# Doubling the adjacency piece width, halving the raw and transposed rings, and refitting the per-block epilogue schedule

A Trainium2 kernel in raw Bass, reviewed for correctness before it was run.

## The reference

~~~python
import numpy as np
import jax
import jax.numpy as jnp
def _softmax(x, axis=-1):
    return jax.nn.softmax(x, axis=axis)
def _gelu(x):
    return jax.nn.gelu(x, approximate=True)
def _silu(x):
    return jax.nn.silu(x)
def _sigmoid(x):
    return jax.nn.sigmoid(x)
def _layernorm(x, axis=-1, eps=1e-05):
    m = jnp.mean(x, axis=axis, keepdims=True)
    v = jnp.var(x, axis=axis, keepdims=True)
    return (x - m) / jnp.sqrt(v + eps)
def _scatter_add(tgt, idx, src, axis=0):
    return tgt.at[idx].add(src)
def _segment_sum(src, seg, n):
    return jax.ops.segment_sum(src, seg, n)
kernel_name = 'mk_adj_resnorm_d1_adj_r2_2981d6'
def setup_inputs(seed: int=0):
    np.random.seed(seed)
    _w = jnp.asarray
    def _rec_inputs():
        import jax
        import jax.numpy as jnp
        _gk = jax.random.key(seed)
        x = -0.000929 + 1 * jax.random.normal(jax.random.fold_in(_gk, 1), (8192, 64), jnp.float32)
        _w = (1.0 + jnp.arange(8192, dtype=jnp.float32)) ** (-0.5)
        _w = _w / _w.mean()
        _pij = jnp.clip(0.00195312 * _w[:, None] * _w[None, :], 0.0, 1.0)
        _a = jax.random.uniform(jax.random.fold_in(_gk, 2), (8192, 8192)) < _pij
        _a = jnp.logical_or(_a, jnp.eye(8192, dtype=bool))
        _af = _a.astype(jnp.float32)
        _af = _af * jax.random.uniform(jax.random.fold_in(_gk, 3), (8192, 8192), jnp.float32, 0.05, 1)
        adj = _af
        return (x, adj)
    x, adj = _rec_inputs()
    def _L0_gnn_setup():
        import jax, jax.numpy as jnp
        import numpy as np
        N = 8192
        F_IN = 64
        F_OUT = 64
        key = jax.random.key(seed)
        k1, k2, k3 = jax.random.split(key, 3)
        inp = jax.random.normal(k1, (N, F_IN), dtype=jnp.float32)
        adj = jax.random.uniform(k2, (N, N), dtype=jnp.float32)
        limit = np.sqrt(6.0 / (F_IN + F_OUT)).astype(np.float32)
        W = jax.random.uniform(k3, (F_IN, F_OUT), dtype=jnp.float32, minval=-limit, maxval=limit)
        b = jnp.zeros((F_OUT,), dtype=jnp.float32)
        return {'input': inp, 'adj': adj, 'W': W, 'b': b}
    _L0_gnn_all = _L0_gnn_setup()
    _L0_gnn_in = {k: v for k, v in _L0_gnn_all.items() if k in ('W', 'b')}
    del _L0_gnn_all
    return {'x': x, 'adj': adj, 'L0_gnn_W': _L0_gnn_in['W'], 'L0_gnn_b': _L0_gnn_in['b']}
def reference(x, adj, L0_gnn_W, L0_gnn_b):
    import jax
    import jax.numpy as jnp
    def _L0_gnn_ref(input, adj, W, b):
        import jax, jax.numpy as jnp
        import numpy as np
        N = 8192
        F_IN = 64
        F_OUT = 64
        h = input @ W
        out = adj @ h + b
        return out
    x = _layernorm(x + _L0_gnn_ref(x, adj, L0_gnn_W, L0_gnn_b), axis=-1)
    return x
_drawn_inputs = setup_inputs
def setup_inputs(seed=0):
    import zlib
    import numpy as np
    out = dict(_drawn_inputs(seed))
    spreads = {'L0_gnn_b': (0.0, 0.1)}
    factors = {}
    for name, (base, spread) in spreads.items():
        noise = np.random.default_rng([zlib.crc32(name.encode()), seed]).standard_normal(out[name].shape)
        drawn = base * np.exp(spread * noise) if base else spread * noise
        out[name] = jnp.asarray(drawn.astype(out[name].dtype))
    for name, factor in factors.items():
        out[name] = (out[name] * factor).astype(out[name].dtype)
    return out
~~~

## The kernel before

This version passed the check below.

~~~python
import concourse.bass as bass
from concourse import mybir
from contextlib import ExitStack
def gnn_residual_layernorm(nc: bass.Bass, x: bass.AP, adj: bass.AP, w: bass.AP, bias: bass.AP, out: bass.AP):
    fp32 = mybir.dt.float32
    ALU = mybir.AluOpType
    ACT = mybir.ActivationFunctionType
    P = 128
    SQ = 32
    NQ = P // SQ
    N, F = x.shape
    QUAD = N // NQ
    CHUNKS = QUAD // SQ
    ROWS = 512
    BLOCKS = N // ROWS
    SUB = ROWS // SQ
    TILES = ROWS // P
    WIDTH = 256
    PIECES = QUAD // WIDTH
    CPP = WIDTH // SQ
    CPT = CPP // 2
    RAW = 4
    TRN = 4
    PAIRS = CHUNKS // 2
    GROUP = 4
    GROUPS = PAIRS // GROUP
    EPS = 1e-5
    assert PIECES % RAW == 0 and PIECES % TRN == 0 and CHUNKS * F * 4 == CPP * ROWS * 4
    ctx = ExitStack()
    with ctx:
        def sb(name, shape):
            return ctx.enter_context(nc.sbuf_tensor(name, shape, fp32))
        def pb(name, shape):
            return ctx.enter_context(nc.psum_tensor(name, shape, fp32))
        def sem(name):
            return ctx.enter_context(nc.semaphore(name))
        raw = sb("raw", [P, RAW, SUB, WIDTH])
        trn = sb("trn", [P, TRN, CPP, SUB, SQ])
        h = sb("h", [P, CHUNKS, F])
        x_chunks = trn[:, TRN - 1, :, :, :].rearrange("p c s q -> p (c s q)")
        x_rows = sb("x_rows", [P, BLOCKS, TILES * F])
        x_t = sb("x_t", [P, 2, GROUP * P])
        w2 = sb("w2", [P, F])
        bias_all = sb("bias_all", [P, TILES, F])
        ident = sb("ident", [P, P])
        fold = sb("fold", [P, F])
        sum_t = sb("sum_t", [P, 2, ROWS])
        y = sb("y", [P, TILES, F])
        centred = sb("centred", [P, TILES, F])
        normed = sb("normed", [P, 2, TILES, F])
        stats = sb("stats", [P, TILES, 6])
        moments = sb("moments", [P, TILES, 2])
        var_eps = sb("var_eps", [P, TILES])
        rstd = sb("rstd", [P, TILES])
        minus_half = sb("minus_half", [P, TILES])
        eps = sb("eps", [P, TILES])
        acc = [pb(f"acc{i}", [P, ROWS]) for i in range(2)]
        rows_ps = pb("rows_ps", [P, TILES, F])
        xt_ps = acc
        h_ps = [[pb(f"h_ps{g}{e}", [P, GROUP * F]) for e in range(2)] for g in range(2)]
        x_landed = sem("x_landed")
        w_landed = sem("w_landed")
        bias_landed = sem("bias_landed")
        rows_landed = sem("rows_landed")
        piece_landed = [sem(f"piece_landed{i}") for i in range(RAW)]
        consts_zeroed = sem("consts_zeroed")
        consts_ready = sem("consts_ready")
        bias_added = sem("bias_added")
        x_transposed = sem("x_transposed")
        x_t_ready = sem("x_t_ready")
        h_done = sem("h_done")
        h_ready = sem("h_ready")
        half_ready = sem("half_ready")
        piece_used = sem("piece_used")
        sum_ready = sem("sum_ready")
        rows_ready = sem("rows_ready")
        y_ready = sem("y_ready")
        moments_ready = sem("moments_ready")
        var_eps_ready = sem("var_eps_ready")
        rstd_ready = sem("rstd_ready")
        centred_ready = sem("centred_ready")
        normed_ready = sem("normed_ready")
        stored = [sem(f"stored{i}") for i in range(2)]
        adj_v = adj.rearrange("(b s q) (a k w) -> b a k q s w", s=SUB, q=SQ, a=NQ, k=PIECES)
        x_v = x.rearrange("(a c r) k -> a r c k", a=NQ, r=SQ)
        x_rows_v = x.rearrange("(b p t) k -> p b (t k)", b=BLOCKS, t=TILES)
        out_v = out.rearrange("(b p t) k -> b p t k", b=BLOCKS, t=TILES)
        block = ctx.enter_context(nc.Block())
        def over_blocks(engine, body):
            for parity in range(2):
                body(parity, parity, True)
            with nc.Fori(1, BLOCKS // 2, 1, engines=[engine]) as i:
                for parity in range(2):
                    body(i * 2 + parity, parity, False)
        def load_quadrants(eng, b, k, first, quadrants):
            if not (first and k < RAW):
                eng.wait_ge(half_ready, (b * PIECES + k - RAW + 1) * 2)
            for a in quadrants:
                eng.dma_start(raw[a * SQ:(a + 1) * SQ, k % RAW, :, :], adj_v[b, a, k]).then_inc(
                    piece_landed[k % RAW], 16)
        @block.sync
        def _(sp):
            for a in range(NQ):
                sp.dma_start(x_chunks[a * SQ:(a + 1) * SQ, :].rearrange("p (c k) -> p c k", k=F),
                             x_v[a]).then_inc(x_landed, 16)
            def body(b, parity, peeled):
                first = peeled and parity == 0
                for k in range(PIECES):
                    load_quadrants(sp, b, k, first, (0, 1))
            over_blocks(mybir.EngineType.SP, body)
        @block.scalar
        def _(act):
            def keep_h(g):
                act.wait_ge(h_done, g + 1)
                for e in range(2):
                    last = nc.scalar.copy(
                        h[:, :, :].rearrange("p (g n e) f -> p g e n f", e=2, n=GROUP)[:, g, e],
                        h_ps[g % 2][e][:, :].rearrange("p (n f) -> p n f", f=F))
                last.then_inc(h_ready, 1)
            act.dma_start(w2[0:F, :], w).then_inc(w_landed, 16)
            act.dma_start(w2[F:2 * F, :], w).then_inc(w_landed, 16)
            for k in range(RAW):
                load_quadrants(act, 0, k, True, (2, 3))
            for g in range(GROUPS):
                act.wait_ge(x_transposed, g + 1)
                if g >= 2:
                    act.wait_ge(h_done, g - 1)
                nc.scalar.copy(x_t[:, g % 2, :], xt_ps[g % 2][:, :]).then_inc(x_t_ready, 1)
                if g >= 1:
                    keep_h(g - 1)
            keep_h(GROUPS - 1)
            def body(b, parity, peeled):
                first = peeled and parity == 0
                for k in range(PIECES):
                    if not (first and k < RAW):
                        load_quadrants(act, b, k, first, (2, 3))
                    if k == 6 and not first:
                        evacuate(b - 1, 1 - parity)
            def evacuate(b, parity):
                act.wait_ge(piece_used, (b + 1) * PIECES)
                nc.scalar.copy(sum_t[:, parity, :], acc[parity][:, :]).then_inc(sum_ready, 1)
            over_blocks(mybir.EngineType.Activation, body)
            evacuate(BLOCKS - 1, 1)
        @block.tensor
        def _(pe):
            pe.wait_ge(consts_ready, 1)
            pe.wait_ge(x_landed, 16 * NQ)
            pe.wait_ge(w_landed, 32)
            def h_group(g):
                pe.wait_ge(x_t_ready, g + 1)
                if g >= 2:
                    pe.wait_ge(h_ready, g - 1)
                for n in range(GROUP):
                    for e in range(2):
                        last = nc.tensor.matmul(h_ps[g % 2][e][:, n * F:(n + 1) * F],
                                                x_t[e * F:(e + 1) * F, g % 2, n * P:(n + 1) * P],
                                                w2[e * F:(e + 1) * F, :], start=True, stop=True)
                last.then_inc(h_done, 1)
            for g in range(GROUPS):
                if g >= 2:
                    pe.wait_ge(x_t_ready, g - 1)
                for n in range(GROUP):
                    at = (g * GROUP + n) * 2 * F
                    last = nc.tensor.transpose(xt_ps[g % 2][:, n * P:(n + 1) * P],
                                               x_chunks[:, at:at + 2 * F], ident[:, :])
                last.then_inc(x_transposed, 1)
                if g >= 1:
                    h_group(g - 1)
            h_group(GROUPS - 1)
            def body(b, parity, peeled):
                first = peeled and parity == 0
                for k in range(PIECES):
                    if first:
                        pe.wait_ge(h_ready, GROUPS)
                    if k == 0 and not peeled:
                        pe.wait_ge(sum_ready, b - 1)
                    for half in range(2):
                        pe.wait_ge(half_ready, (b * PIECES + k) * 2 + half + 1)
                        for c in range(CPT):
                            cc = half * CPT + c
                            chunk = k * CPP + cc
                            e = chunk % 2
                            last = nc.tensor.matmul(
                                acc[parity][e * F:(e + 1) * F, :], h[:, chunk, :],
                                trn[:, k % TRN, cc, :, :].rearrange("p s q -> p (s q)"),
                                start=(chunk < 2), stop=(chunk >= CHUNKS - 2))
                    last.then_inc(piece_used, 1)
                    if k == 3 and not first:
                        to_rows(b - 1, 1 - parity, peeled)
            def to_rows(b, parity, zeroth):
                pe.wait_ge(sum_ready, b + 1)
                if not zeroth:
                    pe.wait_ge(y_ready, b)
                for t in range(TILES):
                    last = nc.tensor.matmul(rows_ps[:, t, :],
                                            sum_t[:, parity, :].rearrange("m (p t) -> m t p", t=TILES)[:, t, :],
                                            fold[:, :], start=True, stop=True)
                last.then_inc(rows_ready, 1)
            over_blocks(mybir.EngineType.PE, body)
            to_rows(BLOCKS - 1, 1, False)
        @block.vector
        def _(dve):
            def add_rows(b, zeroth):
                if not zeroth:
                    dve.wait_ge(centred_ready, b)
                dve.wait_ge(rows_ready, b + 1)
                nc.vector.tensor_tensor(y[:, :, :].rearrange("p t f -> p (t f)"),
                                        rows_ps[:, :, :].rearrange("p t f -> p (t f)"),
                                        x_rows[:, b, :], ALU.add).then_inc(y_ready, 1)
            def row_stats(b):
                dve.wait_ge(y_ready, b + 1)
                for t in range(TILES):
                    nc.vector.bn_stats(stats[:, t, :], y[:, t, :])
            def row_moments(b):
                dve.drain()
                for t in range(TILES):
                    last = nc.vector.bn_aggr(moments[:, t, :], stats[:, t, :])
                last.then_inc(moments_ready, 1)
            def body(b, parity, peeled):
                first = peeled and parity == 0
                for k in range(PIECES):
                    if first and k < RAW:
                        dve.wait_ge(piece_landed[k % RAW], 16 * NQ)
                    else:
                        dve.wait_ge(piece_landed[k % RAW], (b * (PIECES // RAW) + k // RAW + 1) * 16 * NQ)
                    if first and k == TRN - 1:
                        dve.wait_ge(x_transposed, GROUPS)
                    if not (first and k < TRN):
                        dve.wait_ge(piece_used, b * PIECES + k - TRN + 1)
                    for half in range(2):
                        c = half * CPT
                        nc.vector.transpose(
                            trn[:, k % TRN, c:c + CPT, :, :],
                            raw[:, k % RAW, :, c * SQ:(c + CPT) * SQ].rearrange("p s (c r) -> p c s r", r=SQ),
                        ).then_inc(half_ready, 1)
                    if not first:
                        if k == 4:
                            if peeled:
                                dve.wait_ge(bias_added, 1)
                            add_rows(b - 1, peeled)
                        elif k == 5:
                            row_stats(b - 1)
                        elif k == 6:
                            row_moments(b - 1)
            over_blocks(mybir.EngineType.DVE, body)
            add_rows(BLOCKS - 1, False)
            row_stats(BLOCKS - 1)
            row_moments(BLOCKS - 1)
        @block.gpsimd
        def _(pool):
            pool.memset(ident[:, :], 0.0).then_inc(consts_zeroed, 1)
            pool.memset(fold[:, :], 0.0).then_inc(consts_zeroed, 1)
            pool.memset(minus_half[:, :], -0.5).then_inc(consts_zeroed, 1)
            pool.memset(eps[:, :], EPS).then_inc(consts_zeroed, 1)
            pool.wait_ge(consts_zeroed, 4)
            pool.affine_select(out=ident[:, :], in_=ident[:, :], compare_op=ALU.not_equal, fill=1.0,
                               base=0, pattern=[[-1, P]], channel_multiplier=1).then_inc(consts_zeroed, 1)
            pool.affine_select(out=fold[:, :], in_=fold[:, :], compare_op=ALU.not_equal, fill=1.0,
                               base=0, pattern=[[-1, F]], channel_multiplier=1).then_inc(consts_zeroed, 1)
            pool.wait_ge(consts_zeroed, 6)
            pool.affine_select(out=fold[:, :], in_=fold[:, :], compare_op=ALU.not_equal, fill=1.0,
                               base=-F, pattern=[[-1, F]], channel_multiplier=1).then_inc(consts_ready, 1)
            pool.dma_start(bias_all[:, :, :], bias.rearrange("(a b f) -> a b f", a=1, b=1).to_broadcast([P, TILES, F])
                           ).then_inc(bias_landed, 16)
            pool.dma_start(x_rows[:, :, :], x_rows_v).then_inc(rows_landed, 16)
            pool.wait_ge(bias_landed, 16)
            pool.wait_ge(rows_landed, 16)
            for b in range(BLOCKS):
                last = pool.tensor_tensor(x_rows[:, b, :], x_rows[:, b, :],
                                          bias_all[:, :, :].rearrange("p t f -> p (t f)"), ALU.add)
            last.then_inc(bias_added, 1)
            def normalise(b, parity, first):
                pool.wait_ge(moments_ready, b + 1)
                pool.tensor_tensor(var_eps[:, :], moments[:, :, 1], eps[:, :],
                                   ALU.add).then_inc(var_eps_ready, 1)
                pool.wait_ge(var_eps_ready, b + 1)
                pool.tensor_tensor(rstd[:, :], var_eps[:, :], minus_half[:, :],
                                   ALU.pow).then_inc(rstd_ready, 1)
                pool.wait_ge(rstd_ready, b + 1)
                if not first:
                    pool.wait_ge(stored[parity], (b // 2) * 16)
                pool.tensor_tensor(centred[:, :, :], y[:, :, :],
                                   moments[:, :, 0:1].to_broadcast([P, TILES, F]),
                                   ALU.subtract).then_inc(centred_ready, 1)
                pool.wait_ge(centred_ready, b + 1)
                pool.tensor_tensor(normed[:, parity, :, :], centred[:, :, :],
                                   rstd[:, :].rearrange("p (t a) -> p t a", a=1).to_broadcast([P, TILES, F]),
                                   ALU.mult).then_inc(normed_ready, 1)
                pool.wait_ge(normed_ready, b + 1)
                pool.dma_start(out_v[b], normed[:, parity, :, :]).then_inc(stored[parity], 16)
            normalise(0, 0, True)
            normalise(1, 1, True)
            with nc.Fori(1, BLOCKS // 2, 1, engines=[mybir.EngineType.Pool]) as i:
                for parity in range(2):
                    normalise(i * 2 + parity, parity, False)
            for parity in range(2):
                pool.wait_ge(stored[parity], BLOCKS // 2 * 16)
_INS = ['x', 'adj', 'L0_gnn_W', 'L0_gnn_b']
_OUTS = [((8192, 64), 'float32')]
def kernel(**inputs):
    import numpy as _np
    import concourse.bacc as _bacc
    from concourse import mybir as _mybir
    from concourse.bass_utils import run_bass_kernel_spmd as _run
    nc = _bacc.Bacc("TRN2", target_bir_lowering=False, num_devices=1)
    arrays, args = {}, []
    for name in _INS:
        a = _np.ascontiguousarray(inputs[name])
        arrays[f"in_{name}_dram"] = a
        args.append(nc.dram_tensor(f"in_{name}_dram", a.shape, _mybir.dt.from_np(a.dtype), kind="ExternalInput").ap())
    for i, (shape, dtype) in enumerate(_OUTS):
        dt = _mybir.dt.from_np(_np.dtype(dtype))
        args.append(nc.dram_tensor(f"out_{i}_dram", shape, dt, kind="ExternalOutput").ap())
    gnn_residual_layernorm(nc, *args)
    r = _run(nc, [arrays], core_ids=[0])
    return r.results[0]["out_0_dram"]
~~~

## The change

The change streams the adjacency matrix in pieces 512 columns wide instead of 256, so each DMA run is 2 KiB and each VectorE transpose covers twice the data. Ring depths `RAW` and `TRN` drop from 4 to 2 to keep the SBUF footprint the same. The x staging area becomes the first half of the last transposed slot. With four pieces per block instead of eight, the evacuation, row transpose, residual add and aggregation of the layernorm statistics of the previous block move to earlier piece indices.

~~~diff
--- before.py
+++ after.py
@@ -14,19 +14,19 @@
     ROWS = 512
     BLOCKS = N // ROWS
     SUB = ROWS // SQ
     TILES = ROWS // P
-    WIDTH = 256
+    WIDTH = 512
     PIECES = QUAD // WIDTH
     CPP = WIDTH // SQ
     CPT = CPP // 2
-    RAW = 4
-    TRN = 4
+    RAW = 2
+    TRN = 2
     PAIRS = CHUNKS // 2
     GROUP = 4
     GROUPS = PAIRS // GROUP
     EPS = 1e-5
-    assert PIECES % RAW == 0 and PIECES % TRN == 0 and CHUNKS * F * 4 == CPP * ROWS * 4
+    assert PIECES % RAW == 0 and PIECES % TRN == 0
     ctx = ExitStack()
     with ctx:
         def sb(name, shape):
             return ctx.enter_context(nc.sbuf_tensor(name, shape, fp32))
@@ -36,9 +36,9 @@
             return ctx.enter_context(nc.semaphore(name))
         raw = sb("raw", [P, RAW, SUB, WIDTH])
         trn = sb("trn", [P, TRN, CPP, SUB, SQ])
         h = sb("h", [P, CHUNKS, F])
-        x_chunks = trn[:, TRN - 1, :, :, :].rearrange("p c s q -> p (c s q)")
+        x_chunks = trn[:, TRN - 1, :, :, :].rearrange("p c s q -> p (c s q)")[:, 0:CHUNKS * F]
         x_rows = sb("x_rows", [P, BLOCKS, TILES * F])
         x_t = sb("x_t", [P, 2, GROUP * P])
         w2 = sb("w2", [P, F])
         bias_all = sb("bias_all", [P, TILES, F])
@@ -133,9 +133,9 @@
                 first = peeled and parity == 0
                 for k in range(PIECES):
                     if not (first and k < RAW):
                         load_quadrants(act, b, k, first, (2, 3))
-                    if k == 6 and not first:
+                    if k == 2 and not first:
                         evacuate(b - 1, 1 - parity)
             def evacuate(b, parity):
                 act.wait_ge(piece_used, (b + 1) * PIECES)
                 nc.scalar.copy(sum_t[:, parity, :], acc[parity][:, :]).then_inc(sum_ready, 1)
@@ -184,9 +184,9 @@
                                 acc[parity][e * F:(e + 1) * F, :], h[:, chunk, :],
                                 trn[:, k % TRN, cc, :, :].rearrange("p s q -> p (s q)"),
                                 start=(chunk < 2), stop=(chunk >= CHUNKS - 2))
                     last.then_inc(piece_used, 1)
-                    if k == 3 and not first:
+                    if k == 2 and not first:
                         to_rows(b - 1, 1 - parity, peeled)
             def to_rows(b, parity, zeroth):
                 pe.wait_ge(sum_ready, b + 1)
                 if not zeroth:
@@ -233,15 +233,15 @@
                             trn[:, k % TRN, c:c + CPT, :, :],
                             raw[:, k % RAW, :, c * SQ:(c + CPT) * SQ].rearrange("p s (c r) -> p c s r", r=SQ),
                         ).then_inc(half_ready, 1)
                     if not first:
-                        if k == 4:
+                        if k == 3:
                             if peeled:
                                 dve.wait_ge(bias_added, 1)
                             add_rows(b - 1, peeled)
                         elif k == 5:
                             row_stats(b - 1)
-                        elif k == 6:
+                        elif k == 2:
                             row_moments(b - 1)
             over_blocks(mybir.EngineType.DVE, body)
             add_rows(BLOCKS - 1, False)
             row_stats(BLOCKS - 1)
~~~

## The check

The check is the build for the chip, then a run in the instruction-level simulator with its race detector on. The run must end, and the outputs must be finite and agree with the reference within bounds. The ways it can end:

A. it passes
B. a data race: two accesses to the same memory (SBUF, PSUM or DRAM) that nothing orders, a PSUM bank conflict among them
C. a semaphore race: a wait that different increments can meet, or an increment or clear that is not ordered with a wait and can change what the wait sees
D. deadlock or hang: instructions wait on each other for ever, whether the build finds the cycle, the simulator stops, or the run times out
E. NaN or inf turns up in an output or on the way
F. wrong values: finite, but they differ from the reference by more than the check allows
G. a read of memory that was never written or still holds another tile's data, or an access out of bounds
H. the build refuses the kernel: no space, an operand or instruction that the hardware rules do not allow, or a check of the builder such as low-precision accumulation
I. the chip stops the program with an error

## The review, before the run

The constants become `PIECES = 2048/512 = 4`, `CPP = 16`, `CPT = 8` and `RAW = TRN = 2`. Every `for k in range(PIECES)` loop now runs over 0..3.

**Checked and found safe**
- Space: `raw` is 2·16·512·4 = 64 KiB per partition and `trn` is 64 KiB, both as before.
- `x_chunks` takes 4096 of the 8192 elements of `trn` slot 1. VectorE waits `x_transposed >= GROUPS` at `k == TRN - 1`, which is slot 1's first write.
- `raw` reuse: the load of piece n waits `half_ready >= (n-1)*2`, so piece n-2 is fully transposed. Both loading queues use this wait.
- `trn` reuse: the transpose of piece n waits `piece_used >= n-1`, so the matmuls on piece n-2 are done.
- `piece_landed`: each slot gains 64 per piece, and the threshold `(b*2 + k//2 + 1)*64` matches. A slot's next load cannot start before the previous one was consumed.
- ScalarE issues load (b,2) before `evacuate(b-1)`. TensorE therefore reaches its own `k == 2`, and `to_rows` gets `sum_ready`. No cycle there.
- `sum_t`: `to_rows(b-2)` precedes block b's matmuls in TensorE order, and `evacuate(b)` waits for all of block b's pieces.
- `rows_ps`: `to_rows` waits for the preceding `y_ready`, and `add_rows` waits `rows_ready`.
- Counts: `moments_ready` rises 15 times in the blocks and once in the tail. `rows_ready` and `y_ready` also reach 16. No wait is left unmet.

**The least trustworthy place: the VectorE epilogue**

The branches are now `if k == 3: add_rows`, `elif k == 5: row_stats(b - 1)` and `elif k == 2: row_moments(b - 1)`. Since `range(PIECES)` is 0..3, `k == 5` never occurs. `row_stats` runs only once, in the tail for block 15.

`row_moments` has also moved ahead of `add_rows`. The dependency is add, then statistics, then aggregation. The code now aggregates at k=2 and adds at k=3.

Trace b=1, the first block with an epilogue:
- At k=2, `row_moments(0)` drains and runs `bn_aggr(moments[:, t, :], stats[:, t, :])`. No instruction has written `stats`, and it has its own allocation. The simulator's fill makes it NaN, so `moments` becomes NaN.
- `moments_ready` reaches 1 and GpSimd starts `normalise(0)`. It computes `var_eps`, `rstd` and `centred` from NaN moments. It also reads `y`, whose first write is `add_rows(0)` at k=3, after two transposes of 4096 elements per partition.
- The stored rows of block 0 would be NaN. Blocks 1 to 14 have the same defect; only the tail block gets real statistics.

The reordering also breaks the handshake on `y` and `moments`:
- `moments_ready` used to imply that `y` was complete. Now the GpSimd read of `y` in `normalise(0)` and the VectorE write in `add_rows(0)` have no ordering.
- `row_moments(1)` at b=2 can overwrite `moments` without waiting for `normalise(0)`, because the `centred_ready` wait sits in the later `add_rows(1)`.

These are real races, but the conflicting access in each comes after the first `bn_aggr`. `add_rows(0)` follows it by a whole piece of transposes. A detector that acts on accesses as they run meets the unwritten `stats` first.

The remaining doubt is the form of the report: NaN at `bn_aggr` or in the output, an explicit unwritten read, or the race on `y` if intermediate NaN is tolerated. Nothing before b=1, k=2 looks unordered or refused by the build.

Chances: A 1%, B 26%, C 1%, D 2%, E 47%, F 2%, G 19%, H 1%, I 1%.

Forecast: E

## The result

The version read memory that it had not written, or went out of bounds.

~~~text
RuntimeError: Attempt to read data for sbuf tensor stats (id: 19) accessed memory that's uninitialized
~~~

## Why

**The fault**

The change halves `PIECES` from 8 to 4, so `for k in range(PIECES)` in VectorE's `body` runs over 0, 1, 2, 3. The epilogue branches there no longer fit that range:

- `if k == 3:` runs `add_rows(b - 1, peeled)`, which writes `y`.
- `elif k == 5:` runs `row_stats(b - 1)`, the only writer of `stats` inside `body`. It is an unchanged line and can no longer be reached.
- `elif k == 2:` runs `row_moments(b - 1)`, the reader of `stats`.

The remaining call, `row_stats(BLOCKS - 1)`, stands after `over_blocks` and serves block 15 only.

The events up to the message can be counted out. `over_blocks` first runs `body(0, 0, True)`. There `first` is true, so no epilogue runs. Next comes `body(1, 1, True)`, where `first` is false. At `k == 2` it calls `row_moments(0)`, which drains and then runs `nc.vector.bn_aggr(moments[:, t, :], stats[:, t, :])` with `t` equal to 0.

No instruction has written `stats` by then, and it has its own allocation. The simulator refuses the read: "Attempt to read data for sbuf tensor stats (id: 19) accessed memory that's uninitialized". The message names no instruction, but only `bn_aggr` reads `stats`, and this is the first `bn_aggr` VectorE executes.

**The repair**

No repair is shown. A small one the code supports (not run) keeps the chain in dependency order at the last piece and drops the two `elif` branches:

```
if k == 3:
    if peeled:
        dve.wait_ge(bias_added, 1)
    add_rows(b - 1, peeled)
    row_stats(b - 1)
    row_moments(b - 1)
```

`row_stats` then runs for every block, after `y_ready` and before `bn_aggr`. The tail already issues the same three calls back to back, and that tail was in the version that passed.

By reading, this would cure the fault named here. It also restores what `moments_ready` stood for: `y` is complete when GpSimd starts `normalise`. The `centred_ready` wait in `add_rows` again precedes the next write of `moments`.

Weaker edits fail by reading:

- Zeroing `stats` would silence this message and leave blocks 0 to 14 without statistics of their own rows.
- Changing only `k == 5` to `k == 1` would make VectorE wait on `y_ready` before the `add_rows` that raises it, later in its own program.
- Moving only `row_stats` to `k == 3` leaves the first `bn_aggr` at `k == 2` ahead of it.

**Lines without a part in it**

The smaller rings, the `x_chunks` slice, the shortened assertion, `evacuate` at `k == 2` on ScalarE and `to_rows` at `k == 2` on TensorE play no part. `WIDTH = 512` matters only because it halves the trip count.

**Not settled**

The run stopped at this read. It does not show whether the race on `y` (`normalise(0)` against `add_rows(0)`) would have been reported, nor whether the new widths and rings pass once the epilogue is repaired.

## On a chip

Yes, it would do harm: `bn_aggr` would take whatever bytes `stats` holds, so blocks 0 to 14 would be normalised with moments not computed from their rows, and `normalise(0)` could read `y` before `add_rows(0)` writes it. This rests on the code; what the chip's SBUF would hold there is not shown.

## The review in hindsight

The review named the cause exactly: the unreachable `k == 5`, the aggregation moved ahead of the add, and the first `bn_aggr` at b=1, k=2 reading unwritten `stats`. It chose another letter, E at 47 per cent against 19 for G.

The step that went wrong is "The simulator's fill makes it NaN, so `moments` becomes NaN." It assumed that the read is let through and that the fault shows first in what the read yields. The review's own later sentence points the other way: "A detector that acts on accesses as they run meets the unwritten `stats` first." At that access nothing has yet been computed from `stats`. `stats` has no earlier writer of any kind, so the instruction is a plain read of unwritten memory, and a NaN in `moments` could only be a consequence of it. Following that sentence to its end would have put G ahead of E.

The review did see the ambiguity and listed "an explicit unwritten read" among the possible reports. Its judgement that the races on `y` and `moments` come later than this read agrees with the result.

## What to carry to other kernels

When a change shortens a loop, list every comparison against its index, including lines the diff leaves alone, and check that each value still occurs. Then put the stages tied to those values in order and confirm that each producer still precedes its consumer on the first trip that runs them. A stage that also runs once after the loop does not cover the trips inside it. When the first event of a fault is a VectorE read of an SBUF buffer with no earlier writer, expect this simulator to report that read before any NaN it would spread.
